# A change to a kernel

A Trainium2 kernel in raw Bass. Each change is traced through the code before it is run; then its result is given, and at the end why.

## The inputs

From the reference program:

~~~python
kernel_name = 'mk_adaln_d1_jaxref_r4_b2df3d'
~~~

The reference program's inputs, by name, type and shape:

~~~text
L0_attn_x: float32 [2, 2048, 256]
L0_attn_Wq: float32 [256, 256]
L0_attn_bq: float32 [256]
L0_attn_Aq: float32 [8, 256]
L0_attn_Bq: float32 [256, 8]
L0_attn_Wk: float32 [256, 256]
L0_attn_bk: float32 [256]
L0_attn_Ak: float32 [8, 256]
L0_attn_Bk: float32 [256, 8]
L0_attn_Wv: float32 [256, 256]
L0_attn_bv: float32 [256]
L0_attn_Av: float32 [8, 256]
L0_attn_Bv: float32 [256, 8]
L0_attn_Wo: float32 [256, 256]
L0_attn_bo: float32 [256]
L0_attn_Ao: float32 [8, 256]
L0_attn_Bo: float32 [256, 8]
L0_ffn_gate_w: float32 [8, 256]
L0_ffn_shared_gate: float32 [512, 256]
L0_ffn_shared_up: float32 [512, 256]
L0_ffn_shared_down: float32 [256, 512]
L0_ffn_r_gate: float32 [8, 512, 256]
L0_ffn_r_up: float32 [8, 512, 256]
L0_ffn_r_down: float32 [8, 256, 512]
L0_c: float32 [2, 256]
L0_wmod: float32 [256, 1536]
~~~

## The kernel

This version passes the check below. Parts that the changes do not touch are left out, as marked.

~~~python
from contextlib import ExitStack
import numpy as np
import concourse.bass as bass
from concourse import mybir
F32 = mybir.dt.float32
BF16 = mybir.dt.bfloat16
U32 = mybir.dt.uint32
ALU = mybir.AluOpType
ACT = mybir.ActivationFunctionType
AX = mybir.AxisListType
P = 128
B, S, D = 2, 2048, 256
H, DH = 16, 16
R = 8
LORA_SCALE = 2.0
F, E = 512, 8
T = B * S
HALF = D // P
FC = F // P
CH = 512
NCH = T // CH
CPB = S // CH
TPC = CH // P
NT = T // P
KT = S // P
NH = B * H
ROWS = 6 * DH
NTILE = NT + E - 1
NSLOT = NTILE * P
ZERO = 3
EPS = 1e-5
AHEAD = 2
Q_RUNS = ((0, 0, 3), (3, 0, 2), (5, 0, 1))
K_RUNS = ((0, 0, 3), (3, 1, 2), (5, 2, 1))
# ... lines 35 to 45 stand in the diff
        eng.wait_ge(semaphore, n)
class Region:
    def __init__(self, nc, start, end):
        self.nc, self.at, self.end = nc, start, end
    def __call__(self, name, shape, dt=F32):
        size = int(np.prod(shape[1:])) * (2 if dt == BF16 else 4)
        t = self.nc.alloc_sbuf_tensor_at(name, shape, dt, offset=self.at)
        self.at += -(-size // 32) * 32
        assert self.at <= self.end, name
        return t
class Steps:
    def __init__(self, eng, sem):
        self.eng, self.sem, self.count, self.loop = eng, sem, 0, None
    def __call__(self, ins):
        ins.then_inc(self.sem, 1)
        self.count += 1
        self.eng.wait_ge(self.sem, self.count if self.loop is None else self.loop + self.count)
    def turns(self, index, per):
        self.loop, self.first = index * per, self.count
    def close(self, trips, per):
        assert self.count == self.first + per, (self.count, self.first, per)
        self.count, self.loop = self.first + trips * per, None
def buffers(name, shape, dt, region, n=2):
    return [region(f"{name}{i}", shape, dt) for i in range(n)]
def block_kernel(nc, io, out):
    with ExitStack() as ctx:
        names = {}
        def sem(name):
            names[name] = ctx.enter_context(nc.semaphore(name))
            return names[name]
        ps = ctx.enter_context(nc.psum_tensor("ps", [P, 8, 512], F32))
        def scratch(name, shape, dt=F32):
            return nc.dram_tensor(name, shape, dt, kind="Internal").ap()
        qk_dram = scratch("qk_parts", (2, 3, B * D, S), BF16)
        o_dram = scratch("head_out", (NH, P, CH))
# ... lines 81 to 95 stand in the diff
        rowmod = held("rowmod", [P, B, 4, D])
        gbo = held("gbo", [P, B, D])
        wgT = held("wgT", [P, HALF, F])
        wuT = held("wuT", [P, HALF, F])
        wdT = held("wdT", [P, FC, D])
# ... lines 101 to 107 stand in the diff
        v_all = r("v_all", [P, NT, D])
        order = ((NH - 2) % NB, (NH - 3) % NB, (NH - 1) % NB)
        vs = {n: r(f"vs{n}", [P, KT, 32]) for n in order[:2]}
# ... lines 111 to 143 left out
        rest = buffers("rest", [P, CH], F32, Region(nc, prob_at, experts_at), UQ)
        r = Region(nc, experts_at, top)
# ... lines 146 to 152 stand in the diff
        for u in range(2):
            o_in.append(r(f"o_in{u}", [P, HALF, CH]))
            l_in.append(r(f"l_in{u}", [P, HALF, CH]))
            x_in.append(r(f"x_in{u}", [P, TPC, D]))
        x1 = buffers("x1", [P, TPC, D], F32, r)
        h2 = buffers("h2", [P, TPC, D], F32, r)
        h2Tc = buffers("h2Tc", [P, HALF, CH], F32, r)
# ... lines 160 to 173 stand in the diff
        tcmp = r("tcmp", [P, 40, E])
        tile_f = r("tile_f", [P, 40])
        tile_e = r("tile_e", [P, 40], U32)
        sc_x = buffers("sc_x", [P, XW], F32, r, NSC)
        sc_ix = buffers("sc_ix", [P, 1], U32, r, NSC)
        route_end = r.at
        sgate = buffers("sgate", [P, CH], F32, r)
# ... lines 181 to 198 stand in the diff
        s_eps = sem("s_eps")
        s_const = sem("s_const")
# ... lines 201 to 223 left out
        s_ones = sem("s_ones")
# ... lines 225 to 235 left out
        s_zero = sem("s_zero")
# ... lines 237 to 249 left out
        s_h2st = [sem(f"s_h2st{u}") for u in range(2)]
        s_h2_free = sem("s_h2_free")
# ... lines 252 to 257 stand in the diff
        s_sig = sem("s_sig")
        s_scx = [sem(f"s_scx{u}") for u in range(NSC)]
        s_scat = [sem(f"s_scat{u}") for u in range(NSC)]
# ... lines 261 to 263 left out
        s_gu_free = sem("s_gu_free")
        s_y = sem("s_y")
# ... lines 266 to 293 stand in the diff
        rows = lambda dram, t, n: dram[bass.ds(t * P, n * P), :].rearrange("(t p) d -> p t d", p=P)
        def root(act, g):
            act.wait_ge(s_var, g + 1)
            act.activation(std[:], mv[:, :, 1], ACT.Sqrt, bias=eps[:, 0:1]).then_inc(s_std, 1)
        def normalize(dve, step, g, u, nth):
            dve.wait_ge(s_x[u], 16 * (nth + 1))
# ... lines 300 to 308 left out
            wait(dve, s_xn_free, g - 1)
# ... lines 310 to 313 left out
        def setup_sync(sp):
            for u in range(2):
                sp.dma_start(x_t[u][:], rows(io["x"], u * TPC, TPC)).then_inc(s_x[u], 16)
            for dst, src in sync_loads:
                sp.dma_start(dst[:], src).then_inc(s_const, 16)
            for dst, name in ((wgT, "wgT"), (wuT, "wuT"), (wdT, "wdT")):
                sp.dma_start(dst[:], io[name]).then_inc(s_shared, 16)
# ... lines 321 to 328 left out
        def setup_tensor(pe):
            pe.wait_ge(s_const, CONST)
            for m in range(4):
                for k in range(HALF):
                    mm = pe.matmul(ps[:, m, k * D:(k + 1) * D], loA[:, m, k * P:(k + 1) * P], loB[:, m, :],
                                   start=True, stop=True)
            mm.then_inc(s_lora, 1)
            pe.wait_ge(s_csilu, 1)
            for v in range(2 * HALF):
                for k in range(HALF):
                    mm = pe.matmul(ps[:, 4, v * B:(v + 1) * B], wmod[:, k, v * P:(v + 1) * P], cS[:, k, :],
                                   start=(k == 0), stop=(k == 1))
            mm.then_inc(s_mcol, 1)
            pe.wait_ge(s_crow, 1)
            pe.wait_ge(s_weff, 1)
            for b in range(B):
                for c in range(2):
                    for k in range(HALF):
                        mm = pe.matmul(ps[:, 2 * b + c, :], cB[:, k, b, :],
                                       wmod[:, k, (c + 1) * 512:(c + 2) * 512], start=(k == 0), stop=(k == 1))
            mm.then_inc(s_mrow, 1)
# ... lines 350 to 356 stand in the diff
            dve.wait_ge(s_csilu, 1)
            dve.tensor_copy(cB[:], cS[:].unsqueeze(3).to_broadcast([P, HALF, B, P])).then_inc(s_crow, 1)
            dve.tensor_scalar(bqk[:, 0:2], bqk_in[:, 0:2], 0.25, None, ALU.mult)
# ... lines 360 to 372 left out
        def gates_vector(dve, step):
# ... lines 374 to 382 left out
            dve.tensor_tensor(gbo[:], rowmod[:, :, 0, :], bo_row[:].unsqueeze(1).to_broadcast([P, B, D]), ALU.mult).then_inc(s_gates, 1)
        def project_sync(sp):
            def load(g, u):
                sp.dma_start(x_t[u][:], rows(io["x"], g * TPC, TPC)).then_inc(s_x[u], 16)
            def store(g, b, j):
                for o in range(UQ):
                    half = o % 2
                    sp.wait_ge(s_qf_free, UQ + UQ * g + o + 1)
                    dst = qk_dram[o // 2].rearrange("s (b c) t -> c s b t", b=B)
                    sp.dma_start(dst[half * P:(half + 1) * P, :, bass.ds(b, 1), bass.ds(j * CH, CH)].squeeze(2),
                                 parts[o][:]).then_inc(s_parts[o], 16)
# ... lines 394 to 400 left out
        def project_tensor(pe):
            pe.sem_inc(s_v, 1)
            def turn(g, u):
                pe.wait_ge(s_norm, g + 1)
                pe.wait_ge(s_hT, g)
                for k in range(HALF):
                    for t in range(TPC):
                        mm = pe.transpose(ps[:, k, t * P:(t + 1) * P], xn[u][:, t, k * P:(k + 1) * P], ident[:])
                mm.then_inc(s_xn_free, 1)
            def proj(g, u):
                pe.wait_ge(s_hT, g + 1)
                for o in range(4):
                    pe.wait_ge(s_qbank_free, UQ * g + o + 1)
                    for k in range(HALF):
                        mm = pe.matmul(ps[:, 2 + o % 2, :], wqkv[:, o // 2, k, (o % 2) * P:(o % 2 + 1) * P],
                                       hT[u][:, k, :], start=(k == 0), stop=(k == 1))
                    mm.then_inc(s_unit, 1)
                for t in range(TPC):
                    pe.wait_ge(s_vbank_free, TPC * g + t + 1)
                    for k in range(HALF):
                        mm = pe.matmul(ps[:, 4 + t % 2, 0:D], hT[u][:, k, t * P:(t + 1) * P], wqkv[:, 2, k, :],
# ... lines 422 to 432 left out
        def project_scalar(act):
# ... lines 434 to 443 left out
            def take(g):
                for o in range(UQ):
                    bank, scale = 2 + o % 2, 0.25 if o < 2 else 1.0
                    act.wait_ge(s_unit, UQ * g + o + 1)
                    act.wait_ge(s_qf_free, UQ * g + o + 1)
                    act.activation(qf[o][:], ps[:, bank, :], ACT.Identity, bias=bqk[:, o:o + 1], scale=scale)
                    act.wait_ge(s_parts[o], 16 * (g + 1))
                    act.activation(parts[o][:, 0, :], ps[:, bank, :], ACT.Identity, bias=bqk[:, o:o + 1],
                                   scale=scale).then_inc(s_qbank_free, 1)
# ... lines 453 to 491 left out
        nth = lambda h: h[0] + h[1] // NB
# ... lines 493 to 531 left out
            def turn(h, last):
                if last >= 2:
                    sp.wait_ge(s_score, 2 * KT * num(h))
                    stack(plus(h, 2))
                head_store(plus(h, -1))
                if last >= 1:
                    maxima(plus(h, 1), last == 1)
                if last == 1:
                    fetch_sums(sp, 0)
                    store_inverse(sp, 0)
# ... lines 542 to 559 left out
        def attend_tensor(pe):
# ... lines 561 to 599 left out
            def turn(h, after):
                for kt in range(1, KT + 1 if after else KT):
                    s = (h, kt) if kt < KT else (plus(h, 1), 0)
                    first, who = LEAD + CPB * (kt - 1), plus(h, 1)
                    turns = first == UNITS and after >= 1
# ... lines 605 to 635 left out
        def attend_vector(dve, step):
# ... lines 637 to 640 left out
            def head(h, last=False):
# ... lines 642 to 650 left out
                dve.wait_ge(s_mrows[buf(h)], 32 * (nth(h) + 1))
# ... lines 652 to 655 left out
            dve.sem_inc(s_ring, 1)
            for p in range(NB):
                dve.sem_inc(s_mrows[p], 32)
# ... lines 659 to 667 left out
        def attend_scalar(act):
            act.sem_inc(s_exp_free, AHEAD)
            act.sem_inc(s_hstore, 16)
# ... lines 671 to 677 left out
            def head_copy(n):
                act.wait_ge(s_prob_free, AHEAD + KT * (n + 1))
# ... lines 680 to 689 left out
        def attend_gpsimd(pool, step):
            pool.wait_ge(s_rest, UQ * NCH)
            for p in range(NB):
# ... lines 693 to 699 stand in the diff
                pool.tensor_copy(vs[buf(h)][:, :, 0:DH],
                                 v_all[:, bass.ds(n // H * KT, KT), bass.ds(n % H * DH, DH)]).then_inc(s_vs, 1)
# ... lines 702 to 704 left out
                pool.wait_ge(s_parts[o], 16 * (NCH + 1))
            padded = xs_dram.rearrange("(n p) d -> p n d", p=P)
# ... lines 707 to 712 stand in the diff
                    stage((i, NB + u))
                    dst, name = ((rgT, "rgT"), (ruT, "ruT"), (rdT, "rdT"))[u]
                    pool.dma_start(dst[:, bass.ds(i, 1)], io[name][:, bass.ds(i, 1)]).then_inc(s_expert, 16)
                zero(i)
            for n in range(NB * (E + 1), NH):
                pool.wait_ge(s_prob_free, AHEAD + KT * (n - NB + 1))
                stage((0, n))
                zero(n - NB * (E + 1) + E)
        def merge_load(sp, g, u, b, j):
# ... lines 722 to 728 left out
            sp.dma_start(x_in[u][:], rows(io["x"], g * TPC, TPC)).then_inc(s_oin[u], 16)
        def merge_sync(sp):
            load = lambda *chunk: merge_load(sp, *chunk)
            def store(g, u):
                sp.wait_ge(s_x1, g + 1)
                sp.dma_start(rows(x1_dram, g * TPC, TPC), x1[u][:]).then_inc(s_x1st[u], 16)
                sp.wait_ge(s_h2, g + 1)
                sp.dma_start(rows(h2_dram, g * TPC, TPC), h2[u][:]).then_inc(s_h2st[u], 16)
# ... lines 737 to 742 stand in the diff
            store(0, 0)
            sp.wait_ge(s_x1, 2)
            load(3, 1, 0, 3)
            store(1, 1)
# ... lines 747 to 754 left out
        OUT_BANK = (0, 5)
        def merge_tensor(pe):
            pe.wait_ge(s_exp_free, AHEAD + 2 * KT * NH)
            pe.wait_ge(s_ring, MAXIMA * NH + 1)
            def out_proj(g, u):
                pe.wait_ge(s_on, g + 1)
                wait(pe, s_x1, g - 1)
                for t in range(TPC):
                    for k in range(HALF):
                        mm = pe.matmul(ps[:, OUT_BANK[u] + t // 2, t % 2 * D:(t % 2 + 1) * D], o_in[u][:, k, t * P:(t + 1) * P],
                                       woT[:, k, :], start=(k == 0), stop=(k == 1))
                mm.then_inc(s_op, 1)
            def turn(g, u):
                pe.wait_ge(s_h2, g + 1)
                pe.wait_ge(s_h2T, g + 1)
                for k in range(HALF):
                    for t in range(TPC):
                        mm = pe.transpose(ps[:, 2 + k, t * P:(t + 1) * P], h2[u][:, t, k * P:(k + 1) * P], ident[:])
                mm.then_inc(s_h2_free, 1)
            def route_logits(g, u):
                pe.wait_ge(s_h2T, g + 2)
                pe.wait_ge(s_lg, g + 1)
                for t in range(TPC):
                    for k in range(HALF):
                        mm = pe.matmul(ps[:, 4, t * E:(t + 1) * E], h2Tc[u][:, k, t * P:(t + 1) * P],
                                       gateT[:, k, :], start=(k == 0), stop=(k == 1))
                mm.then_inc(s_lgp, 1)
# ... lines 782 to 791 left out
        def merge_vector(dve, step):
            def divide(g, u, nth):
                dve.wait_ge(s_oin[u], 80 * (nth + 1))
                dve.tensor_tensor(o_in[u][:], o_in[u][:], l_in[u][:], ALU.mult).then_inc(s_on, 1)
            def residual(g, u, nth, b):
                dve.wait_ge(s_op, g + 1)
                dve.wait_ge(s_x1st[u], 16 * (nth + 1))
                step(dve.tensor_tensor(x1[u][:], ps[:, OUT_BANK[u]:OUT_BANK[u] + 2, :].rearrange(
                                           "p c (t d) -> p (c t) d", d=D),
                                       rowmod[:, bass.ds(b, 1), 0, :].to_broadcast([P, TPC, D]), ALU.mult))
                dve.wait_ge(s_xb, g + 1)
                dve.tensor_tensor(x1[u][:], x1[u][:], x_in[u][:], ALU.add).then_inc(s_x1, 1)
                dve.wait_ge(s_x1, g + 1)
                for t in range(TPC):
                    st = dve.bn_stats(stats2[:, t, :], x1[u][:, t, :])
                step(st)
                hold(dve)
                for t in range(TPC):
                    a = dve.bn_aggr(mv2[:, t, :], stats2[:, t, :])
                a.then_inc(s_var2, 1)
# ... lines 812 to 864 left out
        def merge_scalar(act):
# ... lines 866 to 870 left out
            def take(g, u):
                act.wait_ge(s_h2_free, g + 1)
                for k in range(HALF):
                    act.copy(h2T[:, k, bass.ds(g * CH, CH)], ps[:, 2 + k, :])
                    a = act.copy(h2Tc[u][:, k, :], ps[:, 2 + k, :])
                a.then_inc(s_h2T, 1)
            def take_logits(g):
                act.wait_ge(s_lgp, g + 1)
                act.copy(logits[:, bass.ds(TPC * g, TPC), :].rearrange("p t e -> p (t e)"),
                         ps[:, 4, 0:TPC * E]).then_inc(s_lg, 1)
# ... lines 881 to 891 left out
        def route_vector(dve, step):
# ... lines 893 to 927 left out
            step(dve.tensor_tensor(rt[:], rt[:], onehot[:], ALU.mult))
            step(dve.tensor_reduce(rix[:], rt[:], AX.X, ALU.add))
            dve.tensor_copy(slot[:], rix[:])
            step(dve.tensor_tensor(tcmp[:], count40.unsqueeze(2).to_broadcast([P, 40, E]),
                                   p.unsqueeze(1).to_broadcast([P, 40, E]), ALU.is_ge))
# ... lines 933 to 945 stand in the diff
                sp.wait_ge(s_h2st[u], 16 * (NCH // 2 + 1))
                sp.wait_ge(s_x1st[u], 16 * (NCH // 2 + 1))
            def load(g, u):
                sp.dma_start(xr[u][:], rows(x1_dram, g * TPC, TPC)).then_inc(s_xr[u], 16)
            def token_rows(i, u):
                wait(sp, s_scat[u], 16 * i)
                sp.dma_start(sc_x[u][:, 0:D], h2_dram[bass.ds((NSC * i + u) * P, P), :]).then_inc(s_scx[u], 16)
# ... lines 953 to 956 left out
            def store(g, u):
                sp.wait_ge(s_x2, g + 2)
                sp.dma_start(rows(x2_dram, g * TPC, TPC), xr[u][:]).then_inc(s_x2st[u], 16)
            with sp.Fori(0, NCH // 2 - 1) as i:
                for u in range(2):
                    for v in range(NSC):
                        token_rows(2 * i + u + 1, v)
                    store(2 * i + u, u)
                    sp.wait_ge(s_x2st[u], 16 * (i + 1))
# ... lines 966 to 982 stand in the diff
            with pool.Fori(0, NT // NSC) as i:
                step.turns(i, NSC)
                for u in range(NSC):
                    scatter(i, u)
            step.close(NT // NSC, NSC)
        def shared_tensor(pe):
            pe.wait_ge(s_shared, 48)
            pe.sem_inc(s_gu_free, AHEAD)
            pe.wait_ge(s_lg, NCH + 1)
            def gate_up(g):
                for fc in range(FC):
                    pe.wait_ge(s_gu_free, FC * g + fc + 1)
                    for w, bank in ((wgT, 2 + 2 * (fc % 2)), (wuT, 3 + 2 * (fc % 2))):
                        for k in range(HALF):
                            mm = pe.matmul(ps[:, bank, :], w[:, k, fc * P:(fc + 1) * P],
                                           h2T[:, k, bass.ds(g * CH, CH)], start=(k == 0), stop=(k == 1))
                    mm.then_inc(s_gu, 1)
            def down(g, u):
                pe.wait_ge(s_gu_free, AHEAD + FC * (g + 1))
                pe.wait_ge(s_x2, g + 1)
                for t in range(TPC):
                    for fc in range(FC):
                        mm = pe.matmul(ps[:, 6 + t // 2, t % 2 * D:(t % 2 + 1) * D], hid[u][:, fc, t * P:(t + 1) * P],
                                       wdT[:, fc, :], start=(fc == 0), stop=(fc == FC - 1))
                mm.then_inc(s_y, 1)
# ... lines 1008 to 1023 left out
        def shared_vector(dve, step):
            def hidden(g, u):
                for fc in range(FC):
                    dve.wait_ge(s_silu, FC * g + fc + 1)
                    if fc == 0:
                        wait(dve, s_y, g - 1)
                    dve.tensor_tensor(hid[u][:, fc, :], sgate[fc % 2][:], ps[:, 3 + 2 * (fc % 2), :],
                                      ALU.mult).then_inc(s_gu_free, 1)
            def residual(g, u, nth, b):
                dve.wait_ge(s_y, g + 1)
                step(dve.tensor_tensor(ymod[:], ps[:, 6:8, :].rearrange("p c (t d) -> p (c t) d", d=D),
                                       rowmod[:, bass.ds(b, 1), 3, :].to_broadcast([P, TPC, D]), ALU.mult))
                dve.wait_ge(s_xr[u], 16 * (nth + 1))
                dve.tensor_tensor(xr[u][:], xr[u][:], ymod[:], ALU.add).then_inc(s_x2, 1)
                dve.wait_ge(s_x2, g + 2)
            dve.sem_inc(s_x2, 1)
            hidden(0, 0)
            hidden(1, 1)
            with dve.Fori(0, NCH // 2 - 1) as i:
                step.turns(i, 2)
                for u in range(2):
                    residual(2 * i + u, u, i, i // 2)
# ... lines 1046 to 1240 stand in the diff
            project_sync(sp)
            attend_sync(sp)
# ... lines 1243 to 1249 stand in the diff
            project_tensor(pe)
            attend_tensor(pe)
# ... lines 1252 to 1265 left out
        def _(dve):
            step = Steps(dve, s_chain["dve"])
            setup_vector(dve, step)
            project_vector(dve, step)
            gates_vector(dve, step)
# ... lines 1271 to 1279 stand in the diff
            project_gpsimd(pool)
# ... lines 1281 to 1287 stand in the diff
    def experts(w):
        return w.transpose(2, 0, 1).reshape(-1, P, E, w.shape[1]).transpose(1, 2, 0, 3)
# ... lines 1290 to 1295 stand in the diff
        "wmod": a["L0_wmod"].reshape(HALF, P, 6 * D).transpose(1, 0, 2),
        "loA": np.stack([at("A" + n) for n in names], 1),
        "loB": np.stack([at("B" + n).T for n in names], 1),
        "wT": np.stack([by_rows(at("W" + n)) for n in names], 1),
# ... lines 1300 to 1306 left out
        "rgT": experts(ffn("r_gate")),
        "ruT": experts(ffn("r_up")),
# ... lines 1309 to 1314 stand in the diff
    import concourse.bacc as bacc
    from concourse.bass_utils import run_bass_kernel_spmd
    nc = bacc.Bacc("TRN2", target_bir_lowering=False, num_devices=1)
    arrays, io = {}, {}
    for name, a in laid_out({k: np.asarray(v) for k, v in inputs.items()}).items():
# ... lines 1320 to 1326 stand in the diff
~~~

## The check

Each version is built for the chip and then run in the instruction-level simulator with its race detector on. The run must end, and the outputs must be finite and agree with the reference within bounds. A version can fail by a data race, a semaphore race, a deadlock, NaN or inf, wrong values, a read of memory that it has not written, or a refusal by the build. The simulator fills memory that was never written with NaN and refuses most reads of bytes that still belong to an earlier tile.

## Change 1, to the kernel above

~~~diff
--- before.py
+++ after.py
@@ -35,11 +35,12 @@
 UNITS = KT * CPB
 LEAD = 4 * CPB
 UQ = 2 * D // P
-XW = D + 1
+TAGS = 4
+XW = D + TAGS
 MAXIMA = UNITS + 1
 RING = 3
 NSC = 4
-NG = 8
+NX = 4
 NB = 3
 def wait(eng, semaphore, n):
     if not isinstance(n, int) or n > 0:
@@ -81,15 +82,13 @@
         rl_dram = scratch("inverse_sums", (NH * CPB, CH))
         h2_dram = scratch("h2_rows", (T, D))
         x1_dram = scratch("x1_rows", (T, D))
-        x2_dram = scratch("x2_rows", (T, D))
+        x2_dram = scratch("x2_rows", (T + P, D))
         xs_dram = scratch("sorted_in", (NSLOT, XW))
-        ys_dram = scratch("sorted_out", (NSLOT, D))
         top = nc.sbuf_usable_end // 32 * 32
         expert_bytes = E * 4 * (2 * HALF * F + FC * D)
         experts_at = top - expert_bytes
         held = Region(nc, -(-nc.sbuf_base // 32) * 32, experts_at)
         ident = held("ident", [P, P])
-        before = held("before", [P, P])
         eps = held("eps", [P, 1])
         woT = held("woT", [P, HALF, D])
         gateT = held("gateT", [P, HALF, E])
@@ -101,7 +100,7 @@
         ones = held("ones", [P, P])
         zero_row = held("zero_row", [P, XW])
         sums = held("sums", [P, CH])
-        logits = held("logits", [P, NT, E])
+        tags = held("tags", [P, NT + 1, TAGS])
         iotas = held("iotas", [P, E + NT + 40])
         stage_at = held.at
         r = Region(nc, stage_at, experts_at)
@@ -146,7 +145,11 @@
         rgT = r("rgT", [P, E, HALF, F])
         ruT = r("ruT", [P, E, HALF, F])
         rdT = r("rdT", [P, E, FC, D])
-        r = Region(nc, stage_at, experts_at)
+        late_at = experts_at - 4 * (P + NT * E)
+        r = Region(nc, late_at, experts_at)
+        before = r("before", [P, P])
+        logits = r("logits", [P, NT, E])
+        r = Region(nc, stage_at, late_at)
         h2T = r("h2T", [P, HALF, T])
         after_h2T = r.at
         o_in, l_in, x_in = [], [], []
@@ -160,14 +163,13 @@
         stats2 = r("stats2", [P, TPC, 6])
         mv2 = r("mv2", [P, TPC, 2])
         std2 = r("std2", [P, TPC])
-        r = Region(nc, after_h2T, experts_at)
+        r = Region(nc, after_h2T, late_at)
         onehot = r("onehot", [P, NT, E])
         ra = r("ra", [P, NT, E])
         rb = r("rb", [P, NT, E])
         rt = r("rt", [P, NT, E])
         rmax = r("rmax", [P, NT])
         rix = r("rix", [P, NT])
-        score = r("score", [P, NT])
         slot = r("slot", [P, NT], U32)
         cmp8 = r("cmp8", [P, E, NT])
         segs = r("segs", [P, 4, E])
@@ -181,18 +183,17 @@
         hid = buffers("hid", [P, FC, CH], F32, r)
         ymod = r("ymod", [P, TPC, D])
         xr = buffers("xr", [P, TPC, D], F32, r)
+        xs = buffers("xs", [P, XW], F32, r, NX)
         r = Region(nc, stage_at, experts_at)
-        xs = buffers("xs", [P, XW], F32, r)
         xsT = buffers("xsT", [P, HALF, P], F32, r)
         esig = buffers("esig", [P, F], F32, r)
         ehid = buffers("ehid", [P, F], F32, r)
         ehT = buffers("ehT", [P, FC, P], F32, r)
-        eout = buffers("eout", [P, D], F32, r)
-        cx = buffers("cx", [P, D], F32, r, NG)
-        cix = buffers("cix", [P, 1], U32, r, NG)
+        eout = buffers("eout", [P, D], F32, r, NX)
+        x2_in = buffers("x2_in", [P, D], F32, r, NX)
+        cix = buffers("cix", [P, 1], U32, r, NX)
+        gsel = buffers("gsel", [P, D], F32, r)
         assert r.at <= after_h2T
-        r = Region(nc, experts_at, top)
-        cy = buffers("cy", [P, D], F32, r, NG)
         block = ctx.enter_context(nc.Block())
         s_chain = {e: sem(f"chain_{e}") for e in ("dve", "act", "pool")}
         s_hold = sem("s_hold")
@@ -252,6 +253,7 @@
         s_h2T = sem("s_h2T")
         s_lgp = sem("s_lgp")
         s_lg = sem("s_lg")
+        s_before = sem("s_before")
         s_oh = sem("s_oh")
         s_rank = sem("s_rank")
         s_route = sem("s_route")
@@ -266,28 +268,28 @@
         s_x2 = sem("s_x2")
         s_x2st = [sem(f"s_x2st{u}") for u in range(2)]
         s_xsc = sem("s_xsc")
-        s_xs = [sem(f"s_xs{u}") for u in range(2)]
+        s_xs = [sem(f"s_xs{u}") for u in range(NX)]
         s_xs_free = sem("s_xs_free")
         s_xsT = sem("s_xsT")
-        s_egu = sem("s_egu")
+        s_egate = sem("s_egate")
+        s_eup = sem("s_eup")
         s_esig = sem("s_esig")
         s_ehid = sem("s_ehid")
         s_ehTp = sem("s_ehTp")
         s_ehT = sem("s_ehT")
         s_ey = sem("s_ey")
         s_eout = sem("s_eout")
-        s_est = [sem(f"s_est{u}") for u in range(2)]
-        s_cx = [sem(f"s_cx{u}") for u in range(NG)]
-        s_cy = [sem(f"s_cy{u}") for u in range(NG)]
+        s_sel = sem("s_sel")
         s_ix = sem("s_ix")
+        s_x2in = [sem(f"s_x2in{u}") for u in range(NX)]
         s_out = sem("s_out")
-        s_ost = [sem(f"s_ost{u}") for u in range(NG)]
+        s_ost = [sem(f"s_ost{u}") for u in range(NX)]
         def hold(eng):
             eng.sem_inc(s_hold, 1)
         sync_loads = [
             (loA, io["loA"]), (loB, io["loB"]), (ident, io["ident"]), (bqk_in, io["bqk"]),
             (bv_row, io["bv"].partition_broadcast(P)), (bo_row, io["bo"].partition_broadcast(P)),
-            (gateT, io["gateT"]), (before, io["before"]), (iotas, io["iotas"]),
+            (gateT, io["gateT"]), (tags, io["tags"]), (iotas, io["iotas"]),
         ]
         scalar_loads = [(cT, io["cT"]), (wT, io["wT"]), (wmod, io["wmod"])]
         CONST = 16 * len(sync_loads + scalar_loads)
@@ -350,7 +352,7 @@
         def setup_vector(dve, step):
             step(dve.memset(eps[:], EPS))
             dve.memset(ones[:], 1.0)
-            step(dve.memset(zero_row[:], 0.0))
+            step(dve.memset(zero_row[:, 0:D], 0.0))
             dve.sem_inc(s_eps, 1)
             normalize(dve, step, 0, 0, 0)
             normalize(dve, step, 1, 1, 0)
@@ -693,7 +695,8 @@
                 step(pool.memset(ks[p][ROWS:ROWS + 2, :], 1.0))
                 step(pool.memset(vs[p][:], 0.0))
                 step(pool.memset(vs[p][:, :, DH:DH + 1], 1.0))
-            pool.sem_inc(s_ones, 1)
+            pool.tensor_copy(zero_row[:, D:XW], tags[:, NT, :]).then_inc(s_ones, 1)
+            pool.wait_ge(s_ones, 1)
             pool.wait_ge(s_vbank_free, AHEAD + NT)
             def stage(h):
                 n = num(h)
@@ -707,6 +710,7 @@
             def zero(piece):
                 pool.dma_start(padded[:, bass.ds(piece * ZERO, ZERO), :],
                                zero_row[:].unsqueeze(1).to_broadcast([P, ZERO, XW])).then_inc(s_zero, 16)
+            pool.dma_start(x2_dram[T:T + P, :], zero_row[:, 0:D]).then_inc(s_zero, 16)
             with pool.Fori(0, E) as i:
                 for u in range(NB):
                     pool.wait_ge(s_prob_free, AHEAD + KT * (NB * i + u + 1))
@@ -737,6 +741,7 @@
             sp.wait_ge(s_head, NH)
             load(1, 1, 0, 1)
             fetch_sums(sp, 1)
+            sp.dma_start(before[:], io["before"]).then_inc(s_before, 16)
             sp.wait_ge(s_x1, 1)
             load(2, 0, 0, 2)
             store_inverse(sp, 1)
@@ -933,13 +938,14 @@
             step(dve.tensor_reduce(tile_f[:], tcmp[:], AX.X, ALU.add))
             dve.tensor_scalar(tile_e[:], tile_f[:], float(E - 1), None, ALU.min).then_inc(s_route, 1)
         def route_tensor(pe):
+            pe.wait_ge(s_before, 16)
             pe.wait_ge(s_oh, 1)
             pe.matmul(ps[:, 0, 0:NT * E], before[:], onehot[:].rearrange("p t e -> p (t e)"), start=True, stop=True)
             pe.matmul(ps[:, 1, 0:NT * E], ones[:], onehot[:].rearrange("p t e -> p (t e)"),
                       start=True, stop=True).then_inc(s_rank, 1)
         def route_scalar(act):
             act.wait_ge(s_oh, 1)
-            act.activation(score[:], rmax[:], ACT.Sigmoid).then_inc(s_sig, 1)
+            act.activation(tags[:, 0:NT, 0], rmax[:], ACT.Sigmoid).then_inc(s_sig, 1)
         def shared_sync(sp):
             sp.wait_ge(s_route, 1)
             for u in range(2):
@@ -966,17 +972,21 @@
                     load(2 * i + u + 2, u)
             for v in range(NSC):
                 token_rows(NCH - 1, v)
-            for u in range(2):
-                store(NCH - 2 + u, u)
+            store(NCH - 2, 0)
+            for u in range(NSC):
+                sp.wait_ge(s_scat[u], 16 * (NT // NSC))
+            for n in range(NX):
+                routed_load(sp, (0, n))
+            store(NCH - 1, 1)
         def scatter_gpsimd(pool, step):
             pool.wait_ge(s_route, 1)
             pool.wait_ge(s_sig, 1)
-            pool.wait_ge(s_zero, 16 * NTILE // ZERO)
+            pool.wait_ge(s_zero, 16 * (NTILE // ZERO + 1))
             def scatter(i, u):
                 pool.wait_ge(s_scx[u], 16 * (i + 1))
                 hold(pool)
                 pool.tensor_copy(sc_ix[u][:], slot[:, bass.ds(NSC * i + u, 1)])
-                step(pool.tensor_copy(sc_x[u][:, D:XW], score[:, bass.ds(NSC * i + u, 1)]))
+                step(pool.tensor_copy(sc_x[u][:, D:XW], tags[:, bass.ds(NSC * i + u, 1), :].squeeze(1)))
                 hold(pool)
                 pool.indirect_dma_start(xs_dram, bass.IndirectOffsetOnAxis(sc_ix[u][:, 0:1], 0), sc_x[u][:],
                                         None).then_inc(s_scat[u], 16)
@@ -1046,195 +1056,186 @@
                     hidden(2 * i + u + 2, u)
             step.close(NCH // 2 - 1, 2)
             residual(NCH - 2, 0, NCH // 2 - 1, B - 1)
-            residual(NCH - 1, 1, NCH // 2 - 1, B - 1)
-        LAST = NTILE - 3
+            return lambda: residual(NCH - 1, 1, NCH // 2 - 1, B - 1)
+        tnum = lambda k: NX * k[0] + k[1]
+        tnth = lambda k: k[0] + k[1] // NX
+        tbuf = lambda k: k[1] % NX
+        pair = lambda k: k[1] % 2
+        def turns(eng, turn, lead, step=None):
+            trips = (NTILE - 3) // NX
+            for n in range(-lead, NX):
+                turn((0, n))
+            with eng.Fori(0, trips - 1) as i:
+                if step:
+                    step.turns(i, NX)
+                for u in range(NX):
+                    turn((i + 1, u))
+            if step:
+                step.close(trips - 1, NX)
+            for n in range(NX * trips, NTILE):
+                turn((0, n))
+        def later(k, n):
+            t = (k[0], k[1] + n)
+            return t if not isinstance(k[0], int) or 0 <= tnum(t) < NTILE else None
+        def routed_load(sp, k):
+            u = tbuf(k)
+            wait(sp, s_xs_free, tnum(k) - NX + 1)
+            wait(sp, s_sel, tnum(k) - NX + 1)
+            sp.dma_start(xs[u][:], xs_dram[bass.ds(tnum(k) * P, P), :]).then_inc(s_xs[u], 16)
         def routed_sync(sp):
-            for u in range(NSC):
-                sp.wait_ge(s_scat[u], 16 * (NT // NSC))
-            sp.wait_ge(s_y, NCH)
-            def load(k, u):
-                sp.wait_ge(s_xs_free, k + 1)
-                sp.dma_start(xs[u][:], xs_dram[bass.ds(k * P, P), :]).then_inc(s_xs[u], 16)
-            def store(k, u):
-                sp.wait_ge(s_eout, k + 2)
-                sp.dma_start(ys_dram[bass.ds(k * P, P), :], eout[u][:]).then_inc(s_est[u], 16)
-            load(0, 0)
-            load(1, 1)
-            load(2, 0)
-            with sp.Fori(0, LAST // 2) as i:
-                for u in range(2):
-                    load(2 * i + u + 3, 1 - u)
-                    store(2 * i + u, u)
-            for k in range(LAST, NTILE):
-                store(k, k % 2)
+            with sp.Fori(1, NTILE // NX) as i:
+                for u in range(NX):
+                    routed_load(sp, (i, u))
+            for n in range(NTILE // NX * NX, NTILE):
+                routed_load(sp, (0, n))
+            for u in range(NX):
+                sp.wait_ge(s_ost[u], 16 * ((NTILE - u + NX - 1) // NX))
         def routed_tensor(pe):
-            pe.sem_inc(s_xs_free, AHEAD)
-            pe.wait_ge(s_x2, NCH + 1)
             pe.wait_ge(s_expert, 48 * E)
-            def turn_in(k, u):
-                pe.wait_ge(s_xsc, k + 1)
-                pe.wait_ge(s_xsT, k)
+            def turn_in(k):
+                pe.wait_ge(s_xsc, tnum(k) + 1)
+                wait(pe, s_xsT, tnum(k))
                 for c in range(HALF):
-                    mm = pe.transpose(ps[:, 0, c * P:(c + 1) * P], xs[u][:, c * P:(c + 1) * P], ident[:])
+                    mm = pe.transpose(ps[:, 0, c * P:(c + 1) * P], xs[tbuf(k)][:, c * P:(c + 1) * P], ident[:])
                 mm.then_inc(s_xs_free, 1)
-            def gate_up(k, u):
-                e = pe.value_load(tile_e[0:1, bass.ds(k, 1)], min_val=0, max_val=E - 1)
-                pe.wait_ge(s_xsT, k + 1)
-                wait(pe, s_ehid, k)
-                for w, bank in ((rgT, 1 + 2 * u), (ruT, 2 + 2 * u)):
-                    for c in range(HALF):
-                        mm = pe.matmul(ps[:, bank, :], xsT[u][:, c, :], w[:, bass.ds(e, 1), c, :].squeeze(1),
-                                       start=(c == 0), stop=(c == 1))
-                mm.then_inc(s_egu, 1)
-                return e
-            def turn_hidden(k, u):
-                pe.wait_ge(s_ehid, k + 2)
-                pe.wait_ge(s_ehT, k + 1)
+            def gate_or_up(k, e, w, bank, done):
+                u = pair(k)
+                for c in range(HALF):
+                    mm = pe.matmul(ps[:, bank + 2 * u, :], xsT[u][:, c, :], w[:, bass.ds(e, 1), c, :].squeeze(1),
+                                   start=(c == 0), stop=(c == 1))
+                mm.then_inc(done, 1)
+            def turn_hidden(k):
+                u = pair(k)
+                pe.wait_ge(s_ehid, tnum(k) + 1)
+                wait(pe, s_ehT, tnum(k))
                 for c in range(FC):
                     mm = pe.transpose(ps[:, 5, c * P:(c + 1) * P], ehid[u][:, c * P:(c + 1) * P], ident[:])
                 mm.then_inc(s_ehTp, 1)
-            def down(k, u):
-                e = pe.value_load(tile_e[0:1, bass.ds(k, 1)], min_val=0, max_val=E - 1)
-                pe.wait_ge(s_ehT, k + 2)
-                pe.wait_ge(s_eout, k + 1)
+            def down(k):
+                u = pair(k)
+                e = expert_of(k)
+                if isinstance(k[0], int) and tnum(k) == 0:
+                    pe.wait_ge(s_x2, NCH + 1)
+                pe.wait_ge(s_ehT, tnum(k) + 1)
+                wait(pe, s_eout, tnum(k) - 1)
                 for c in range(FC):
-                    mm = pe.matmul(ps[:, 6, 0:D], ehT[u][:, c, :], rdT[:, bass.ds(e, 1), c, :].squeeze(1),
+                    mm = pe.matmul(ps[:, 6 + u, 0:D], ehT[u][:, c, :], rdT[:, bass.ds(e, 1), c, :].squeeze(1),
                                    start=(c == 0), stop=(c == FC - 1))
                 mm.then_inc(s_ey, 1)
-            turn_in(0, 0)
-            gate_up(0, 0)
-            turn_in(1, 1)
-            with pe.Fori(0, LAST // 2) as i:
-                for u in range(2):
-                    gate_up(2 * i + u + 1, 1 - u)
-                    turn_hidden(2 * i + u, u)
-                    turn_in(2 * i + u + 2, u)
-                    down(2 * i + u, u)
-            for k in range(LAST, NTILE):
-                if k + 1 < NTILE:
-                    gate_up(k + 1, (k + 1) % 2)
-                turn_hidden(k, k % 2)
-                if k + 2 < NTILE:
-                    turn_in(k + 2, k % 2)
-                down(k, k % 2)
+            def expert_of(k):
+                return pe.value_load(tile_e[0:1, bass.ds(tnum(k), 1)], min_val=0, max_val=E - 1)
+            def turn(k):
+                this, next1, next2 = (later(k, n) for n in range(3))
+                if next1:
+                    e = expert_of(next1)
+                    pe.wait_ge(s_xsT, tnum(next1) + 1)
+                    wait(pe, s_esig, tnum(next1) - 1)
+                    gate_or_up(next1, e, rgT, 1, s_egate)
+                if this:
+                    turn_hidden(this)
+                if next1:
+                    wait(pe, s_ehid, tnum(next1) - 1)
+                    gate_or_up(next1, e, ruT, 2, s_eup)
+                if next2:
+                    turn_in(next2)
+                if this:
+                    down(this)
+            turns(pe, turn, 2)
         def routed_scalar(act):
-            def silu(k, u):
-                act.wait_ge(s_egu, k + 1)
-                wait(act, s_ehid, k)
+            def silu(k):
+                u = pair(k)
+                act.wait_ge(s_egate, tnum(k) + 1)
+                wait(act, s_ehid, tnum(k) - 1)
                 act.activation(esig[u][:], ps[:, 1 + 2 * u, :], ACT.Silu).then_inc(s_esig, 1)
-            def take(k, u):
-                act.wait_ge(s_ehTp, k + 1)
-                wait(act, s_ey, k - 1)
+            def take(k):
+                u = pair(k)
+                act.wait_ge(s_ehTp, tnum(k) + 1)
+                wait(act, s_ey, tnum(k) - 1)
                 act.copy(ehT[u][:].rearrange("p c n -> p (c n)"), ps[:, 5, :]).then_inc(s_ehT, 1)
-            act.sem_inc(s_ehT, 1)
-            silu(0, 0)
-            silu(1, 1)
-            take(0, 0)
-            silu(2, 0)
-            take(1, 1)
-            with act.Fori(1, LAST // 2) as i:
-                for u in range(2):
-                    silu(2 * i + u + 1, 1 - u)
-                    take(2 * i + u, u)
-            for k in range(LAST, NTILE):
-                if k + 1 < NTILE:
-                    silu(k + 1, (k + 1) % 2)
-                take(k, k % 2)
-        def routed_vector(dve):
-            dve.wait_ge(s_x2, NCH + 1)
-            dve.sem_inc(s_ehid, 1)
-            dve.sem_inc(s_eout, 1)
-            def weigh_rows(k, u, nth):
-                dve.wait_ge(s_xs[u], 16 * (nth + 1))
-                dve.tensor_scalar(xs[u][:, 0:D], xs[u][:, 0:D], xs[u][:, D:XW], None, ALU.mult).then_inc(s_xsc, 1)
-            def rows_in(k, u):
-                dve.wait_ge(s_xs_free, AHEAD + k + 1)
-                wait(dve, s_egu, k - 1)
-                dve.tensor_copy(xsT[u][:].rearrange("p c n -> p (c n)"), ps[:, 0, 0:D]).then_inc(s_xsT, 1)
-            def hidden(k, u):
-                dve.wait_ge(s_esig, k + 1)
-                wait(dve, s_ehTp, k - 1)
+            def turn(k):
+                if later(k, 1):
+                    silu(later(k, 1))
+                if later(k, 0):
+                    take(k)
+            turns(act, turn, 1)
+        def routed_vector(dve, step, last_residual):
+            def weigh_rows(k):
+                u = tbuf(k)
+                dve.wait_ge(s_xs[u], 16 * (tnth(k) + 1))
+                dve.tensor_scalar(xs[u][:, 0:D], xs[u][:, 0:D], xs[u][:, D:D + 1], None,
+                                  ALU.mult).then_inc(s_xsc, 1)
+            def rows_in(k):
+                dve.wait_ge(s_xs_free, tnum(k) + 1)
+                wait(dve, s_eup, tnum(k) - 1)
+                dve.tensor_copy(xsT[pair(k)][:].rearrange("p c n -> p (c n)"), ps[:, 0, 0:D]).then_inc(s_xsT, 1)
+            def hidden(k):
+                u = pair(k)
+                dve.wait_ge(s_esig, tnum(k) + 1)
+                dve.wait_ge(s_eup, tnum(k) + 1)
+                wait(dve, s_ehTp, tnum(k) - 1)
                 dve.tensor_tensor(ehid[u][:], esig[u][:], ps[:, 2 + 2 * u, :], ALU.mult).then_inc(s_ehid, 1)
-            def take(k, u, nth):
-                dve.wait_ge(s_ey, k + 1)
-                dve.wait_ge(s_est[u], 16 * nth)
-                dve.tensor_copy(eout[u][:], ps[:, 6, 0:D]).then_inc(s_eout, 1)
-            weigh_rows(0, 0, 0)
-            weigh_rows(1, 1, 0)
-            rows_in(0, 0)
-            rows_in(1, 1)
-            weigh_rows(2, 0, 1)
-            hidden(0, 0)
-            hidden(1, 1)
-            rows_in(2, 0)
-            weigh_rows(3, 1, 1)
-            take(0, 0, 0)
-            hidden(2, 0)
-            rows_in(3, 1)
-            weigh_rows(4, 0, 2)
-            take(1, 1, 0)
-            with dve.Fori(1, LAST // 2) as i:
-                for u in range(2):
-                    hidden(2 * i + u + 1, 1 - u)
-                    rows_in(2 * i + u + 2, u)
-                    weigh_rows(2 * i + u + 3, 1 - u, i + 1 + u)
-                    take(2 * i + u, u, i)
-            for k in range(LAST, NTILE):
-                if k + 1 < NTILE:
-                    hidden(k + 1, (k + 1) % 2)
-                if k + 2 < NTILE:
-                    rows_in(k + 2, k % 2)
-                take(k, k % 2, k // 2)
-        def combine_sync(sp):
+            def select(k):
+                u, flag = pair(k), xs[tbuf(k)][:, D + 2:D + 4]
+                wait(dve, s_eout, tnum(k) - 1)
+                step(dve.tensor_scalar(gsel[u][:], rowmod[:, 0, 3, :], flag[:, 0:1], None, ALU.mult))
+                dve.scalar_tensor_tensor(gsel[u][:], rowmod[:, 1, 3, :], flag[:, 1:2], gsel[u][:], ALU.mult,
+                                         ALU.add).then_inc(s_sel, 1)
+            def index(k):
+                u = tbuf(k)
+                wait(dve, s_ost[u], 16 * tnth(k))
+                dve.tensor_copy(cix[u][:], xs[u][:, D + 1:D + 2]).then_inc(s_ix, 1)
+            def take(k):
+                dve.wait_ge(s_ey, tnum(k) + 1)
+                dve.wait_ge(s_sel, tnum(k) + 1)
+                dve.wait_ge(s_ix, tnum(k) + 1)
+                dve.tensor_tensor(eout[tbuf(k)][:], ps[:, 6 + pair(k), 0:D], gsel[pair(k)][:],
+                                  ALU.mult).then_inc(s_eout, 1)
+            def finish(k):
+                u = tbuf(k)
+                dve.wait_ge(s_eout, tnum(k) + 1)
+                dve.wait_ge(s_x2in[u], 16 * (tnth(k) + 1))
+                dve.tensor_tensor(eout[u][:], eout[u][:], x2_in[u][:], ALU.add).then_inc(s_out, 1)
+            def turn(k):
+                this, next1, next2, next3 = (later(k, n) for n in range(4))
+                if next1:
+                    hidden(next1)
+                if next2:
+                    rows_in(next2)
+                if next3:
+                    weigh_rows(next3)
+                if next1:
+                    index(next1)
+                    select(next1)
+                if this:
+                    take(this)
+                    finish(this)
+                if isinstance(k[0], int) and tnum(k) == -2:
+                    last_residual()
+            turns(dve, turn, 3, step)
+        def routed_gpsimd(pool):
             for u in range(2):
-                sp.wait_ge(s_x2st[u], 16 * NCH // 2)
-            def load(i, u):
-                sp.dma_start(cx[u][:], x2_dram[bass.ds((NG * i + u) * P, P), :]).then_inc(s_cx[u], 16)
-            def store(i, u):
-                sp.wait_ge(s_out, NG * i + u + 1)
-                sp.dma_start(out[bass.ds((NG * i + u) * P, P), :], cx[u][:]).then_inc(s_ost[u], 16)
-            for u in range(NG):
-                load(0, u)
-            with sp.Fori(1, NT // NG) as i:
-                for u in range(NG):
-                    store(i - 1, u)
-                for u in range(NG):
-                    sp.wait_ge(s_ost[u], 16 * i)
-                    load(i, u)
-            for u in range(NG):
-                store(NT // NG - 1, u)
-            for u in range(NG):
-                sp.wait_ge(s_ost[u], 16 * (NT // NG))
-                sp.wait_ge(s_est[u % 2], 16 * ((NTILE + 1 - u % 2) // 2))
-        def combine_gpsimd(pool):
-            for u in range(2):
-                pool.wait_ge(s_est[u], 16 * ((NTILE + 1 - u) // 2))
-            with pool.Fori(0, NT // NG) as i:
-                for u in range(NG):
-                    pool.wait_ge(s_ix, NG * i + u + 1)
-                    hold(pool)
-                    pool.indirect_dma_start(cy[u][:], None, ys_dram,
-                                            bass.IndirectOffsetOnAxis(cix[u][:, 0:1], 0)).then_inc(s_cy[u], 16)
-        def combine_vector(dve, step):
-            def index(t, u):
-                dve.tensor_copy(cix[u][:], slot[:, bass.ds(t, 1)]).then_inc(s_ix, 1)
-            def tile(i, u):
-                dve.wait_ge(s_cy[u], 16 * (i + 1))
-                step(dve.tensor_tensor(cy[u][:], cy[u][:], rowmod[:, bass.ds(i // (NT // NG // B), 1), 3, :]
-                                       .squeeze(1), ALU.mult))
-                dve.wait_ge(s_cx[u], 16 * (i + 1))
-                dve.tensor_tensor(cx[u][:], cx[u][:], cy[u][:], ALU.add).then_inc(s_out, 1)
-                dve.wait_ge(s_out, NG * i + u + 1)
-            for u in range(NG):
-                index(u, u)
-            with dve.Fori(0, NT // NG - 1) as i:
-                step.turns(i, NG)
-                for u in range(NG):
-                    tile(i, u)
-                    index(NG * (i + 1) + u, u)
-            step.close(NT // NG - 1, NG)
-            for u in range(NG):
-                tile(NT // NG - 1, u)
+                pool.wait_ge(s_x2st[u], 16 * NCH // 2)
+            def gather(k):
+                u = tbuf(k)
+                pool.wait_ge(s_ix, tnum(k) + 1)
+                wait(pool, s_out, tnum(k) - NX + 1)
+                hold(pool)
+                pool.indirect_dma_start(x2_in[u][:], None, x2_dram, bass.IndirectOffsetOnAxis(cix[u][:, 0:1], 0)
+                                        ).then_inc(s_x2in[u], 16)
+            def scatter(k):
+                u = tbuf(k)
+                before_k = (k[0], k[1] - 1)
+                wait(pool, s_ost[tbuf(before_k)], 16 * (tnth(before_k) + 1))
+                pool.wait_ge(s_out, tnum(k) + 1)
+                hold(pool)
+                pool.indirect_dma_start(out, bass.IndirectOffsetOnAxis(cix[u][:, 0:1], 0), eout[u][:], None
+                                        ).then_inc(s_ost[u], 16)
+            def turn(k):
+                if later(k, 1):
+                    gather(later(k, 1))
+                if later(k, 0):
+                    scatter(k)
+            turns(pool, turn, 1)
         @block.sync
         def _(sp):
             setup_sync(sp)
@@ -1243,7 +1244,6 @@
             merge_sync(sp)
             shared_sync(sp)
             routed_sync(sp)
-            combine_sync(sp)
         @block.tensor
         def _(pe):
             setup_tensor(pe)
@@ -1271,9 +1271,8 @@
             attend_vector(dve, step)
             merge_vector(dve, step)
             route_vector(dve, step)
-            shared_vector(dve, step)
-            routed_vector(dve)
-            combine_vector(dve, step)
+            last_residual = shared_vector(dve, step)
+            routed_vector(dve, step, last_residual)
         @block.gpsimd
         def _(pool):
             step = Steps(pool, s_chain["pool"])
@@ -1281,7 +1280,7 @@
             attend_gpsimd(pool, step)
             merge_gpsimd(pool, step)
             scatter_gpsimd(pool, step)
-            combine_gpsimd(pool)
+            routed_gpsimd(pool)
 def laid_out(a):
     def by_rows(w):
         return w.T.reshape(-1, P, w.shape[0]).transpose(1, 0, 2)
@@ -1290,6 +1289,7 @@
     names = ("q", "k", "v", "o")
     at = lambda n: a["L0_attn_" + n]
     ffn = lambda n: a["L0_ffn_" + n]
+    token = (np.arange(P)[:, None] + P * np.arange(NT + 1))[:, :, None]
     return {
         "x": at("x").reshape(T, D),
         "cT": a["L0_c"].T.reshape(HALF, P, B).transpose(1, 0, 2),
@@ -1309,6 +1309,7 @@
         "rdT": experts(ffn("r_down")),
         "ident": np.eye(P, dtype=np.float32),
         "before": np.triu(np.ones((P, P), np.float32), 1),
+        "tags": np.concatenate([token * 0, token, token < S, (token >= S) & (token < T)], 2).astype(np.float32),
         "iotas": np.tile(np.concatenate([np.arange(E) - E, P * np.arange(NT), np.arange(40)]), (P, 1)).astype(np.float32),
     }
 def kernel(**inputs):
@@ -1320,7 +1321,7 @@
         a = np.ascontiguousarray(a)
         arrays["in_" + name] = a
         io[name] = nc.dram_tensor("in_" + name, a.shape, mybir.dt.from_np(a.dtype), kind="ExternalInput").ap()
-    out = nc.dram_tensor("out", (T, D), F32, kind="ExternalOutput").ap()
+    out = nc.dram_tensor("out", (T + P, D), F32, kind="ExternalOutput").ap()
     block_kernel(nc, io, out)
     got = run_bass_kernel_spmd(nc, [arrays], core_ids=[0]).results[0]["out"]
-    return got.reshape(B, S, D)
+    return got[:T].reshape(B, S, D)
~~~

### Trace

1. The hunks, in order.
- Constants: TAGS=4, XW=260, NX=4; NG goes.
- DRAM: x2_dram and out gain P rows; ys_dram goes.
- SBUF: `before` and `logits` move to a late region of 1536 bytes below experts_at; `tags` is held; `score` goes; xs (4 slots) moves after xr; eout, x2_in and cix have 4 slots, gsel 2.
- Semaphores: s_before, s_egate/s_eup, s_sel, s_x2in added; s_egu, s_est, s_cx, s_cy gone.
- Setup and attend: `zero_row` is filled in two parts, and x2_dram's tail is zeroed.
- Merge, route, scatter: `before` gets its own DMA, the score goes to `tags[:, 0:NT, 0]`, and scatter copies four columns.
- Shared: the last residual is returned as a lambda and the first four routed loads come early.
- Routed: rewritten on all five engines, with a row gather of x2 and a scatter into `out`; combine is deleted.

2. Space, in bytes. Held: 512+32+2048+64+8192+2048+3·4096+512+1056+2048+544+320 = 29664; before the change it was 30656. h2T takes 32768, so after_h2T is base+62432.
- The merge region takes 6·8192+96+32+32 = 49312, ending at base+111744.
- The route/shared region takes 11584 to route_end, then 4096+16384+4096+8192+4224, or 48576, ending at base+111008.
- Expert weights take 98304. With about 208 KiB usable (the Trainium skill's SBUF page), experts_at is 114688 and late_at 113152.
- The merge region has 1408 bytes spare, less the base; the old code had 1952. The exact base and top are not printed, so a small risk stays.
- Routed buffers in the h2T area: 2048+5·4096+128+2048 = 24704, below 32768.

3. Does the `before` DMA overwrite attention data? It is issued behind `sp.wait_ge(s_head, NH)`. `head_copy` waits `s_prob_free` for all KT tiles of a head. `rest` takes its buffers from the area from prob_at to experts_at, which likely starts with prob. The exact occupant of late_at is left out; if it is prob, the last head's count orders it. PE waits `s_before`, 16. logits is written only after the s_lgp chain.

4. Who writes `zero_row`? DVE writes columns 0 to 255. Pool copies `tags[:, NT, :]` into 256 to 259, after `pool.wait_ge(s_rest, UQ * NCH)`, which descends from PE's `s_const` wait, so tags has landed. `pool.wait_ge(s_ones, 1)` precedes the DMAs. The ones memsets are stepped before that increment, so s_ones keeps its meaning.
s_zero: E + (32−27) = 13 pieces, plus the x2 tail, gives 14·16 = 224, and the wait is 16·(13+1).

5. Padding rows. They carry zero data, score 0, index 4096+p and flags 0. Within one tile the indices differ by partition, so no DMA names a row twice. Different tiles repeat them, but `scatter(k)` first waits for scatter k−1: for (0,0) the count is 16·(−1+1)=0 and is skipped; for (i+1,0) it is buffer 3 at 16·(i+1). The writes are ordered. The gather finds the zeroed tail. Only `got[:T]` is returned, so an unwritten spare row would not matter.
Real tokens: `token` is p+128n, matching `h2_dram[(NSC * i + u) * P ...]`; `token < S` picks rowmod batch 0.

6. Trip counts. trips = 36//4 = 9. Static turns run −lead..3, the loop runs i=0..7 for tiles 4..35, then 36, 37, 38. In the loop the furthest `later` is 35+3 = 38, so it needs no bound. DVE has one step per turn (`select`), so `close(8, 4)` agrees. SP loads 0..3, 4..35, 36..38. Its final waits give 10, 10, 10 and 9 scatters, equal to the tiles of each buffer.

7. Handover of the last residual. SP does store(6,0), waits for all s_scat, loads tiles 0..3, then store(7,1) waits s_x2 ≥ 9. DVE: turn −3 weighs tile 0. Turn −2 runs rows_in(0), which needs PE's turn_in(0), weighs tile 1 and runs the residual. PE has finished shared down(7), whose wait is s_x2 ≥ 8, met by residual 6. No cycle. Pool's gathers wait for 64 on both s_x2st. Can down(0) overwrite bank 6 while the residual reads banks 6 and 7? `pe.wait_ge(s_x2, NCH + 1)` before down(0) closes it.

8. Are early xs loads safe? xs lies past xr in its own bytes, and all scatters have finished, so merge tenants are dead. xsT is over h2T: rows_in(0) follows turn_in(0), which PE issues after every shared matmul, and PE completes matmuls in order by the skill's TensorE page.

9. Slot reuse, for tile k:
- xs: a load waits s_xs_free and s_sel ≥ k−3, so k−4 was transposed and its flags read. index precedes select on DVE, a strict FIFO queue by the skill, so the index column was read too.
- Bank 0: turn_in waits s_xsT ≥ k. xsT: s_eup ≥ k−1, and the gate precedes the up matmul.
- Gate bank: s_esig ≥ k−1. Up bank: s_ehid ≥ k−1. esig: s_ehid ≥ k−1. ehid: s_ehTp ≥ k−1.
- Bank 5: s_ehT ≥ k. ehT: s_ey ≥ k−1. Bank 6+u: s_eout ≥ k−1.
- gsel: s_eout ≥ k−1, and the step separates its two instructions. cix and eout: index waits s_ost for k−4. x2_in: s_out ≥ k−3.
The removed initial increments of s_xs_free, s_ehT, s_ehid and s_eout match the lowered waits.

10. Cycles at turn k=8. DVE hidden(9) needs up(9). PE runs gate(9) (rows_in(9) was turn 7), turn_hidden(8) (hidden(8) was turn 7, take(7) is ACT's turn 7), then up(9). rows_in(10) needs turn_in(10), weighed in turn 7. weigh(11) needs select(7), turn 6. index(9) needs scatter(5), whose finish was turn 5. take(8) needs down(8), hence ACT's take(8) behind silu(9), both available. finish(8) needs gather(8), issued by Pool after scatter(6) on index(8) of turn 7. At k=38 the later tiles are None. Nothing closes a cycle.

11. Operand legality. take reads one PSUM and one SBUF tensor; Pool touches only SBUF and DRAM; the gather and scatter use forms already present. Index values up to 4223 are exact in fp32. Each s_xs, s_x2in and s_ost buffer has one DMA in flight: the load of k+4 follows select(k), gather k+4 follows finish(k), and scatters are serial. tile_e is read after PE's s_xsc wait, which follows DVE's write.

12. Weighing: no count or order fails in the printed lines. The residue is space (step 2) and the tenant of late_at (step 3). The riskiest new access is the repeated padding rows in `out`, closed by `wait(pool, s_ost[tbuf(before_k)], ...)`. The forecast is a pass.

Verdict before the run: it passes the check (chance of passing: 82 in 100).

### Result

The version passed the check.

## Why change 1 passed

A near version failed with a data race:

~~~text
RaceCondition: Single-core race (core 0)
WRITE(out) without proper synchronization with prior op WRITE(out) that updates s_ost1 to 160, but this WRITE only waited on s_ost1 >= 144. Both are SDMA packets (numbered per (queue, engine) ring, over the whole run, in the order their producers registered them): prior is packet #146 on SWDGE queue 0 (qPoolDynamic) engine 0; current is packet #147 on SWDGE queue 0 (qPoolDynamic) engine 0: same ring (engine 0), but no packet from #146 up to (not including) #147 carries DMB or WB, and a bit on the later packet itself orders nothing before it. Remedy: DMB or WB on the earlier packet (or one betw [cut]
[cut]
~~~

From that version to this one:

~~~diff
--- before.py
+++ after.py
@@ -1225,4 +1225,6 @@
             def scatter(k):
                 u = tbuf(k)
+                before_k = (k[0], k[1] - 1)
+                wait(pool, s_ost[tbuf(before_k)], 16 * (tnth(before_k) + 1))
                 pool.wait_ge(s_out, tnum(k) + 1)
                 hold(pool)
~~~

It holds because the routed scatters into `out` run one at a time. They could have broken here: each padding row at partition p carries index T + p, so two tiles with padding at the same partition write the same spare row. The added `wait(pool, s_ost[tbuf(before_k)], 16 * (tnth(before_k) + 1))` makes each scatter wait for the full count of the one before it.

The near version lacks exactly this pair of lines. Its message names a prior WRITE(out) that brings s_ost1 to 160. That is the tenth scatter of buffer 1, tile 9·4+1 = 37. The later write is likely tile 38. It knew only 144, which fits `wait(dve, s_ost[u], 16 * tnth(k))` in index(37), 16·9, reaching Pool through s_ix. With the line, tile 38 waits for 16·(9+1) = 160.

The rule comes from the message and from the Trainium skill's DMA page: two DMAs on the same engine or ring are not ordered; the completion semaphore orders them. If the shared rows are only padding, the collision lands in rows that `got[:T]` drops, so the near version's numbers on a chip would likely survive. That is not run.

The trace in hindsight. Step 5 decided it: it found that different tiles repeat the padding indices and closed this with the wait on scatter k−1. Its counts recompute: 0 for (0,0) and 16·(i+1) on buffer 3 for (i+1,0). Also recounted: 29664 and 111744 bytes, 14·16 = 224 for s_zero, and 10, 10, 10, 9 final scatters.

The pass settles the space doubt of step 2 for this build. It also shows that the checker found no conflict over late_at, the doubt of step 3, whose earlier occupant stands in left-out lines.

To carry over. When a row scatter sends the padding of several tiles to shared spare rows, check that each scatter waits for the previous scatter's full completion count, since sharing a DMA queue does not order two scatters' writes to the same row.
